# A change to a kernel

A Trainium2 kernel in raw Bass. Each change is traced through the code before it is run; then its result is given, and at the end why.

## The inputs

From the reference program:

~~~python
kernel_name = 'mk_decoder_preln_d1_seqx_r8_6490e1'
~~~

The reference program's inputs, by name, type and shape:

~~~text
x: float32 [16, 128, 256]
ctx_512: float32 [16, 128, 64]
L0_attn_Wr: float32 [256, 256]
L0_attn_br: float32 [256]
L0_attn_Wk: float32 [256, 256]
L0_attn_bk: float32 [256]
L0_attn_Wv: float32 [256, 256]
L0_attn_bv: float32 [256]
L0_attn_Wg: float32 [256, 256]
L0_attn_bg: float32 [256]
L0_attn_Wo: float32 [256, 256]
L0_attn_bo: float32 [256]
L0_attn_ln_g: float32 [256]
L0_attn_ln_b: float32 [256]
L0_attn_maa_k: float32 [256]
L0_attn_maa_v: float32 [256]
L0_attn_maa_r: float32 [256]
L0_attn_maa_g: float32 [256]
L0_attn_time_decay: float32 [32]
L0_attn_time_faaaa: float32 [32]
L0_xattn_Wq: float32 [256, 256]
L0_xattn_Wkv_expand: float32 [512, 64]
L0_xattn_Wout: float32 [256, 256]
L0_ffn_router_w: float32 [8, 256]
L0_ffn_w_gate: float32 [8, 256, 176]
L0_ffn_w_up: float32 [8, 256, 176]
L0_ffn_w_down: float32 [8, 176, 256]
L0_ffn_sw_gate: float32 [256, 704]
L0_ffn_sw_up: float32 [256, 704]
L0_ffn_sw_down: float32 [704, 256]
L0_ffn_shared_gate_w: float32 [256]
~~~

## The kernel

This version passes the check below. Parts that the changes do not touch are left out, as marked.

~~~python
from contextlib import ExitStack
import concourse.bass as bass
from concourse import mybir
F32 = mybir.dt.float32
F32R = mybir.dt.float32r
BF16 = mybir.dt.bfloat16
I32 = mybir.dt.int32
ALU = mybir.AluOpType
ACT = mybir.ActivationFunctionType
AX = mybir.AxisListType.X
P = 128
NEG = -1.0e30
def decoder_layer(nc, x, ctx_in, Wr, br, Wk, bk, Wv, bv, Wg, bg, Wo, bo, ln_g, ln_b,
                  maa_k, maa_v, maa_r, maa_g, time_decay, time_faaaa, Wq, Wkv, Wout,
                  router_w, w_gate, w_up, w_down, sw_gate, sw_up, sw_down, shared_gate_w, out):
    B, T, C = x.shape
    H = time_decay.shape[0]
    N = C // H
    L = ctx_in.shape[2]
    XH = 16
    XD = C // XH
    E, _, I = w_gate.shape
    SI = sw_gate.shape[1]
    KC = C // P
    GB = 4
    NG = B // GB
    GT = GB * T
    NR = E * I
    NF = NR + SI
    FB = -(-NF // P)
    FP = FB * P
    LN_EPS = 1e-5
    GN_EPS = 1e-5 * 64
    assert T == P and KC == 2 and GT == 512 and N == 8 and XD == 16 and NF - (FB - 1) * P == 64
    es = ExitStack()
    with es:
        def sb(name, shape, dt):
            return es.enter_context(nc.sbuf_tensor(name, shape, dt))
        def sem(name):
            return es.enter_context(nc.semaphore(name))
# ... lines 41 to 63 left out
        cols = sb("cols", [P, 9, KC], F32)
        BR, BK, BG, LNG, LNB, MR, MK, MV, MG = range(9)
        mhalf = sb("mhalf", [P, GB], F32)
        rev = sb("rev", [P, E], F32)
        AF = sb("AF", [P, 6216], F32)
        AR = sb("AR", [P, 5120], F32R)
# ... lines 70 to 75 left out
        headmean = sb("headmean", [P, P], F32)
        yc = sb("yc", [P, GT], F32)
# ... lines 78 to 87 left out
        def small(n, w):
            taken[0] += n * w
            return AF[:, taken[0] - n * w:taken[0]].rearrange("p (n w) -> p n w", n=n)
# ... lines 91 to 93 left out
        r_z, r_e, r_d, r_w = (small(GB, 2) for _ in range(4))
        cw, cr, cr2 = (small(GB, E + 1) for _ in range(3))
        def tokens(a):
            return AF[:, a:a + GB * C].rearrange("p (b c) -> p b c", b=GB)
        X = tokens(0)
        XX = AF[:, 0:1024].rearrange("p (k b t) -> p k b t", k=KC, b=GB)
        tok = tokens(1024)
        R0 = 2048
        xnT = AF[:, R0:R0 + KC * GB * (T + 1)].rearrange("p (k b t) -> p k b t", k=KC, b=GB)
        xm = AF[:, R0 + 1032:R0 + 2056].rearrange("p (s n) -> p s n", s=2)
        ring = AF[:, R0:R0 + 2048].rearrange("p (s n) -> p s n", s=4)
        gact = AF[:, 4104:5128].rearrange("p (k n) -> p k n", k=KC)
        xv = AF[:, 4104:5192].rearrange("p (b h d) -> p b h d", b=GB, h=XH)
        VW = 4 * N
        vpad = AF[:, 5192:6216].rearrange("p (s n) -> p s n", s=2)
        gn_tmp = ring[:, 3, :]
        def hl(a, n):
            return AR[:, a:a + 2 * n].rearrange("p (s n) -> p s n", s=2)
        mix = [hl(c * 1024, 512) for c in range(3)]
        rkst = [hl(3072 + n * 1024, 512) for n in range(2)]
        stage = [hl(2048 + n * 1024, 512) for n in range(2)]
        xT = AR[:, 0:2048].rearrange("p (s k n) -> p s k n", s=2, k=KC)
        cT = AR[0:L, 4096:5120].rearrange("p (s n) -> p s n", s=2)
        hT = [hl(2048 + s * 1024, 512) for s in range(2)]
        rbd = [AR[:, s * 2560:s * 2560 + 2048].rearrange("p (a j t) -> p a j t", a=4, j=4) for s in range(2)]
        kst4 = [AR[:, s * 2560 + 2048:s * 2560 + 2560].rearrange("p (a t) -> p a t", a=4) for s in range(2)]
        qst = [AR[:, s * 1024:s * 1024 + 512].rearrange("p (a t) -> p a t", a=4) for s in range(4)]
        kst = [AR[:, s * 1024 + 512:s * 1024 + 1024].rearrange("p (a t) -> p a t", a=4) for s in range(4)]
        rD = nc.dram_tensor("r_parts", (H, 4 * N, GT), F32, kind="Internal").ap()
        kD = nc.dram_tensor("k_parts", (H, 4 * N, GT), F32, kind="Internal").ap()
        qD = nc.dram_tensor("q_parts", (XH, 4 * XD, GT), F32, kind="Internal").ap()
        xkD = nc.dram_tensor("xk_parts", (XH, 4 * XD, GT), F32, kind="Internal").ap()
        PS = [es.enter_context(nc.psum_tensor(f"bank{i}", [P, 512], F32)) for i in range(8)]
# ... lines 127 to 163 left out
        rk_out = [sem("rk_out0"), sem("rk_out1")]
        v_ready = sem("v_ready")
        g_ready = sem("g_ready")
        vpad_zero = sem("vpad_zero")
        vpad_ready = sem("vpad_ready")
        rbd_zero = [sem("rbd_zero0"), sem("rbd_zero1")]
        wkv_in = [sem(f"wkv_in{s}") for s in range(2)]
        s_ready = sem("s_ready")
        pt_ready = sem("pt_ready")
        y_part = sem("y_part")
        y_copied = sem("y_copied")
        gn_mean = sem("gn_mean")
        gn_cent = sem("gn_cent")
        gn_sq = sem("gn_sq")
        gn_var = sem("gn_var")
        gn_eps = sem("gn_eps")
        gn_rstd = sem("gn_rstd")
        gn_scaled = sem("gn_scaled")
        y_gated = sem("y_gated")
        y_hi = sem("y_hi")
        y_lo = sem("y_lo")
        wo_ready = sem("wo_ready")
        xbo_ready = sem("xbo_ready")
        x1_ready = sem("x1_ready")
        ctx_turned = sem("ctx_turned")
        cT_hi = sem("cT_hi")
        cT_lo = sem("cT_lo")
        kp_ready = sem("kp_ready")
        vp_ready = sem("vp_ready")
        xv_one = sem("xv_one")
        xv_ready = sem("xv_ready")
        xT_hi = sem("xT_hi")
        xT_lo = sem("xT_lo")
# ... lines 197 to 220 left out
        c3_ready = sem("c3_ready")
        cw_turned = sem("cw_turned")
        cwT_ready = sem("cwT_ready")
        gate_ready = sem("gate_ready")
        up_ready = sem("up_ready")
        cwb_ready = sem("cwb_ready")
        silu_done = sem("silu_done")
        gu_done = sem("gu_done")
        h_done = sem("h_done")
        h_hi = sem("h_hi")
        h_lo = sem("h_lo")
        down_done = sem("down_done")
        x3_ready = sem("x3_ready")
        out_done = sem("out_done")
        PRIMED = 1
        R_EXP = 14
        R_STEPS = 25
        CONSTS = 4 + 4 + 3 + 1 + 3 * 4 + 1 + E + 3
        block = es.enter_context(nc.Block())
        SQ = [(Wr, wAh[:, 0], wAl[:, 0]), (Wk, wAh[:, 1], wAl[:, 1]), (Wv, wAh[:, 2], wAl[:, 2]),
              (Wg, wAh[:, 3], wAl[:, 3]), (Wo, wAh[:, 4], wAl[:, 4]),
              (Wq, wXh[:, 0], wXl[:, 0]), (Wout, wXh[:, 1], wXl[:, 1])]
        NSQ = len(SQ)
        def sq_raw(n):
            return AF[:, 4608 + (n % 2) * 512:5120 + (n % 2) * 512].rearrange("p (o i) -> p o i", o=KC)
        kv_raw = AF[:, 4352:4608].rearrange("p (o l) -> p o l", o=4)
        FW = []
        for hi_t, lo_t, we, ws in ((wGh, wGl, w_gate, sw_gate), (wUh, wUl, w_up, sw_up)):
            for k in range(KC):
                FW.append((hi_t[:, k, 0:NF], lo_t[:, k, 0:NF], NF,
                           [(0, NR, we[:, k * P:(k + 1) * P, :].rearrange("e p i -> p e i"), E),
                            (NR, NF, ws[k * P:(k + 1) * P, :], 0)]))
        wd = w_down.rearrange("e i h -> (e i) h")
        RB = NR // P
        SB = SI // P
# ... lines 256 to 259 left out
        NFW = len(FW)
        DMA_FW = [len(f[3]) for f in FW]
        def fw_raw(n):
            raw = AF[:, (n % 2) * NF:(n % 2) * NF + FW[n][2]]
            return raw.rearrange("p (j c) -> p j c", c=C) if len(FW[n][0].shape) == 3 else raw
        def fw_in(n):
            return 16 * sum(DMA_FW[m] for m in range(n % 2, n + 1, 2))
        tail_raw = AF[0:64, 4608:4608 + C]
        rw_raw = AF[0:E + 2, 5760:5760 + C]
        SMALL = 1 + 9 + 4 + 2
        @block.sync
        def _(sp):
            sp.dma_start(kv_raw, Wkv.rearrange("(o p) l -> p o l", p=P)).then_inc(small_in, 16)
            for n, v in ((BR, br), (BK, bk), (BG, bg), (LNG, ln_g), (LNB, ln_b), (MR, maa_r), (MK, maa_k), (MV, maa_v), (MG, maa_g)):
                with nc.allow_non_contiguous_dma(reason="256 values"):
                    sp.dma_start(cols[:, n, :], v.rearrange("(k p) -> p k", p=P)).then_inc(small_in, 16)
            sp.dma_start(td[:], time_decay.partition_broadcast(P)).then_inc(small_in, 16)
            sp.dma_start(tf[:], time_faaaa.partition_broadcast(P)).then_inc(small_in, 16)
# ... lines 278 to 300 left out
            with sp.Fori(0, NG) as g:
# ... lines 302 to 315 left out
                for u in range(8):
# ... lines 317 to 324 left out
                    for j in range(4):
                        src = bass.AP(rD.tensor, first + j * 32 * GT, [[GT, 32], [P * GT, 4], [1, T]])
                        sp.dma_start(rbd[s][32 * j:32 * j + 32, :, j, :].bitcast(F32), src).then_inc(wkv_in[s], 16)
                sp.wait_ge(y_part, g * 32 + 32)
                sp.dma_start(cx, ctx_in[bass.ds(g * GB, GB)].rearrange("b t c -> t b c")).then_inc(ctx_arrived, 16)
                for n in range(4):
# ... lines 331 to 350 left out
        def _(pool):
            done = [0]
            def made(ins):
                done[0] += 1
                ins.then_inc(consts, 1)
                pool.wait_ge(consts, done[0])
            for t in (ident, identb):
# ... lines 358 to 388 left out
            pool.wait_ge(dk_i, 1)
            pool.tensor_scalar(dist, dist, 0.0, None, ALU.max).then_inc(dk_p, 1)
            pool.wait_ge(dk_a, 1 + H)
            pool.affine_select(out=decay[:], in_=decay[:], compare_op=ALU.is_gt, fill=0.0, base=0,
# ... lines 393 to 399 left out
            for n in range(1, NFW, 2):
                pool.wait_ge(f_hi, n + 1)
                hi, lo, raw = FW[n][0], FW[n][1], fw_raw(n)
                pool.tensor_tensor(lo, raw, hi.bitcast(F32), ALU.subtract).then_inc(f_lo[1], 1)
            with pool.Fori(0, NG) as g:
                def layer_rstd(s):
                    pool.wait_ge(ln_mean, g * 12 + 4 * s + 4)
                    pool.sem_inc(waited_pool, 1)
                    pool.tensor_scalar(ve[:], mv[:, :, 1], LN_EPS, None, ALU.add).then_inc(ln_var, 1)
                    pool.wait_ge(ln_var, g * 3 + s + 1)
                    pool.tensor_tensor(rstd[:], ve[:], mhalf[:], ALU.pow).then_inc(ln_rstd, 1)
                layer_rstd(0)
                pool.wait_ge(x3_ready, g * 2 + PRIMED)
                pool.sem_inc(waited_pool, 1)
                pool.memset(AF[:, 5192:6216], 0.0).then_inc(vpad_zero, 1)
                pool.memset(xnT[:, :, :, 0:1], 0.0).then_inc(edge_zero, 1)
                for c in range(1, 8, 2):
                    pool.wait_ge(mix_hi, g * 8 + c + 1)
                    pool.tensor_tensor(mix[c % 3][:, 1, :], xm[:, c % 2, :], mix[c % 3][:, 0, :].bitcast(F32),
                                       ALU.subtract).then_inc(mix_lo[1], 1)
                pool.wait_ge(xres_in, g * 16 + 16)
                pool.tensor_tensor(X, X, boB[:].unsqueeze(1).to_broadcast([P, GB, C]), ALU.add).then_inc(xbo_ready, 1)
                pool.wait_ge(mix_used, g * 8 + 8)
                for m in range(2):
                    pool.wait_ge(rk_out[m], g * 128 + 128)
                pool.sem_inc(waited_pool, 1)
                pool.memset(AR[:, 2560:4608].bitcast(F32), 0.0).then_inc(rbd_zero[1], 2)
                for q in range(2):
                    pool.wait_ge(gn_eps, g * 2 + q + 1)
                    pool.tensor_tensor(gn_tmp, gn_tmp, mhalf[:, 0:1].to_broadcast([P, GT]), ALU.pow).then_inc(gn_rstd, 1)
                pool.wait_ge(y_lo, g * 2 + 2)
                pool.sem_inc(waited_pool, 1)
                pool.memset(xv[:, :, :, XD:XD + 1], 1.0).then_inc(xv_one, 1)
                pool.memset(c3, 0.0).then_inc(c3_zero, 1)
                layer_rstd(1)
                layer_rstd(2)
                for j in range(FB):
                    pool.wait_ge(h_hi, g * FB + j + 1)
                    pool.tensor_tensor(hT[j % 2][:, 1, :], ring[:, 2 + j % 2, :], hT[j % 2][:, 0, :].bitcast(F32),
                                       ALU.subtract).then_inc(h_lo, 1)
        @block.scalar
        def _(act):
            act.wait_ge(small_in, 16 * SMALL)
            act.activation(td[:], td[:], ACT.Exp).then_inc(dk_a, 1)
            act.wait_ge(dk_v, 2)
# ... lines 445 to 447 left out
            for n in range(NSQ):
                act.wait_ge(w_tp, n + 1)
                act.activation(SQ[n][1], PS[n % 2][:, :].rearrange("p (i o) -> p i o", i=KC), ACT.Copy).then_inc(w_hi, 1)
            act.wait_ge(w_tp, NSQ + 1)
            act.activation(wKh[:], PS[NSQ % 2][0:L, :], ACT.Copy).then_inc(w_hi, 1)
            act.wait_ge(w_tp, NSQ + 2)
            act.activation(wRh[:], PS[(NSQ + 1) % 2][:, 0:KC * (E + 2)].rearrange("p (k e) -> p k e", k=KC), ACT.Copy).then_inc(w_hi, 1)
            for n in range(NFW):
                act.wait_ge(f_in[n % 2], fw_in(n))
                act.activation(FW[n][0], fw_raw(n), ACT.Copy).then_inc(f_hi, 1)
            act.wait_ge(tail_in, 16)
            act.activation(wDh[0:64, FB - 1, :], tail_raw, ACT.Copy).then_inc(f_hi, 1)
            act.sem_inc(out_done, 16 * PRIMED)
            with act.Fori(0, NG) as g:
                act.wait_ge(xn_turned, g * 12 + 4 + PRIMED)
                act.activation(xnT[:, 0, :, 1:T + 1], PS[6][:, :].rearrange("p (b t) -> p b t", b=GB), ACT.Copy).then_inc(xnT_act, 1)
                def mix_part(c):
                    act.wait_ge(xm_ready, g * 8 + c + 1)
                    if c >= 3:
                        act.wait_ge(mix_used, g * 8 + c - 2)
                    act.activation(mix[c % 3][:, 0, :], xm[:, c % 2, :], ACT.Copy).then_inc(mix_hi, 1)
                def rk_part(n):
                    i, m = n // 2, n % 2
                    act.wait_ge(mix_used, g * 8 + 2 * i + 2)
                    if i:
                        act.wait_ge(rk_out[m], g * 128 + 64)
                    act.activation(rkst[m][:, 0, :], PS[2 * i + m][:, :], ACT.Identity,
                                   bias=cols[:, BR + i, m:m + 1]).then_inc(rk_hi, 1)
                for c in range(4):
                    mix_part(c)
# ... lines 478 to 482 left out
                rk_part(3)
                mix_part(6)
                mix_part(7)
                act.wait_ge(mix_used, g * 8 + 8)
                for m in range(2):
                    act.activation(gact[:, m, :], PS[2 + m][:, :], ACT.Silu, bias=cols[:, BG, m:m + 1]).then_inc(g_ready, 1)
                def pad_v(u):
                    half, b = u // 4, u % 4
                    if u == 0:
                        act.wait_ge(v_ready, g * 2 + 2)
                        act.wait_ge(vpad_zero, g + 1)
                    if u >= 2:
                        act.wait_ge(y_part, g * 32 + 4 * (u - 1))
                    act.activation(vpad[:, u % 2, :].rearrange("p (h n) -> p h n", n=VW)[:, :, 0:N],
                                   tok[:, b, half * P:(half + 1) * P].rearrange("p (h n) -> p h n", n=N), ACT.Copy).then_inc(vpad_ready, 1)
                def copy_y(q):
                    act.wait_ge(y_part, g * 32 + 16 * (q + 1))
                    if q:
                        act.wait_ge(y_gated, g * 2 + 1)
                    act.activation(yc[:], PS[4 + q][:, :], ACT.Copy).then_inc(y_copied, 1)
                def square_y(q):
                    act.wait_ge(gn_cent, g * 2 + q + 1)
                    act.activation(gn_tmp, yc[:], ACT.Square).then_inc(gn_sq, 1)
                def gated_hi(q):
                    act.wait_ge(y_gated, g * 2 + q + 1)
                    if q == 0:
                        act.wait_ge(s_ready, g * 32 + 28)
                    act.activation(xT[:, 0, q, :], gact[:, q, :], ACT.Copy).then_inc(y_hi, 1)
                for u in range(6):
                    pad_v(u)
                copy_y(0)
                pad_v(6)
                square_y(0)
                pad_v(7)
                gated_hi(0)
                copy_y(1)
                square_y(1)
                gated_hi(1)
                act.wait_ge(ctx_turned, g + 1)
                act.activation(cT[:, 0, :], PS[2][0:L, :], ACT.Copy).then_inc(cT_hi, 1)
                for m in range(2):
                    act.wait_ge(kp_ready, g * 2 + m + 1)
                    act.activation(stage[m][:, 0, :], PS[3 + m][:, :], ACT.Copy).then_inc(qk_hi, 1)
                act.wait_ge(xn_turned, g * 12 + 8 + PRIMED)
                for k in range(2):
                    act.activation(xT[:, 0, k, :], PS[6 + k][:, :], ACT.Copy).then_inc(xT_hi, 1)
                for m in range(2):
                    act.wait_ge(qp_ready, g * 2 + m + 1)
                    act.wait_ge(qk_out[m], g * 128 + 64)
                    act.activation(stage[m][:, 0, :], PS[m][:, :], ACT.Copy, scale=float(XD) ** -0.5).then_inc(qk_hi, 1)
                def turned_max(u):
                    act.wait_ge(nm_turned, g * 8 + u + 1)
                    act.activation(nmT[:, u % 2, :], PS[6 + u % 2][:, :].bitcast(BF16)[0:16, 0:P], ACT.Copy).then_inc(nmT_ready, 1)
                def exps(u):
                    for qd in (2 * u, 2 * u + 1):
                        act.wait_ge(t_ready, g * 16 + qd + 1)
                        if qd >= 4:
                            act.wait_ge(o_part, g * 16 + qd - 3)
                        act.activation(ring[:, qd % 4, :], PS[2 + qd % 2][:, :], ACT.Exp).then_inc(p_ready, 1)
                turned_max(0)
                for u in range(8):
# ... lines 544 to 547 left out
                for k in range(2):
                    act.activation(xT[:, 0, k, :], PS[6 + k][:, :], ACT.Copy).then_inc(yT_hi, 1)
                act.wait_ge(xn_turned, g * 12 + 12 + PRIMED)
                for k in range(2):
                    act.activation(xT[:, 0, k, :], PS[6 + k][:, :], ACT.Copy).then_inc(xT_hi, 1)
                act.wait_ge(r_step, g * R_STEPS + R_EXP)
                act.activation(r_e[:], r_z[:], ACT.Exp).then_inc(r_exp, 1)
                def silu(j):
                    act.wait_ge(gate_ready, g * FB + j + 1)
                    if j >= 2:
                        act.wait_ge(gu_done, g * FB + j - 1)
                    act.activation(ring[:, j % 2, :], PS[j % 2][:, :], ACT.Silu).then_inc(silu_done, 1)
                silu(0)
                silu(1)
                act.wait_ge(cw_turned, g + 1)
                act.activation(cwT, PS[5][:, :].bitcast(BF16)[0:96, 0:GT], ACT.Copy).then_inc(cwT_ready, 1)
                for j in range(FB):
                    act.wait_ge(h_done, g * FB + j + 1)
                    if j >= 2:
                        act.wait_ge(down_done, g * FB + j - 1)
                    act.activation(hT[j % 2][:, 0, :], ring[:, 2 + j % 2, :], ACT.Copy).then_inc(h_hi, 1)
                    if j + 2 < FB:
                        silu(j + 2)
# ... lines 571 to 573 left out
        def _(pe):
# ... lines 575 to 600 left out
            with pe.Fori(0, NG) as g:
                def three(out_ap, wh, wl, xh, xl, start, stop, skip=False):
                    mm(out_ap, wh, xh, start=start, stop=False, skip_group_check=skip)
                    mm(out_ap, wh, xl, start=False, stop=False, skip_group_check=skip)
                    return mm(out_ap, wl, xh, start=False, stop=stop, skip_group_check=skip)
                def turn_norm(s):
                    for b in range(GB):
                        pe.wait_ge(xn_ready, g * 12 + 4 * s + b + 1)
                        for k in range(KC):
                            last = nc.tensor.transpose(PS[6 + k][:, b * T:(b + 1) * T], tok[:, b, k * P:(k + 1) * P], ident[:])
                        last.then_inc(xn_turned, 1)
                pe.wait_ge(x3_ready, g * 2 + PRIMED)
                turn_norm(0)
                for i in range(4):
# ... lines 615 to 617 left out
                    for k in range(KC):
# ... lines 619 to 630 left out
                        else:
                            for m in range(2):
                                ms = slice(m * P, (m + 1) * P)
                                last = three(PS[base + m][:, :], wAh[:, i, k, ms], wAl[:, i, k, ms], hi, lo, k == 0, k == 1)
                        last.then_inc(mix_used, 1)
                def scores(p):
                    u, i = p // 4, p % 4
                    s = u % 2
                    if p == 0:
                        pe.wait_ge(v_ready, g * 2 + 2)
                        pe.wait_ge(g_ready, g * 2 + 2)
                    if p >= 4:
                        pe.wait_ge(pt_ready, g * 32 + p - 3)
                    if i == 0:
                        pe.wait_ge(wkv_in[s], g * 320 + 80 * (u // 2) + 80)
                    mm(PS[i][:, :], kst4[s][:, i, :], rbd[s][:, i, :, :], start=True, stop=True).then_inc(s_ready, 1)
                def mixed(p):
                    u, i = p // 4, p % 4
                    b, half = u % 4, u // 4
                    if i == 0:
                        pe.wait_ge(vpad_ready, g * 8 + u + 1)
                    pe.wait_ge(pt_ready, g * 32 + p + 1)
                    for j in range(4):
                        a = (4 * i + j) * VW - j * N
                        last = mm(PS[4 + half][32 * i:32 * i + 32, b * T:(b + 1) * T], vpad[:, u % 2, a:a + VW],
                                  ring[:, p % 3, j * T:(j + 1) * T], start=j == 0, stop=j == 3, skip_group_check=True)
                    last.then_inc(y_part, 1)
                def norm_mean(q):
                    pe.wait_ge(y_copied, g * 2 + q + 1)
                    mm(PS[6 + q][:, :], headmean[:], yc[:], start=True, stop=True).then_inc(gn_mean, 1)
                def norm_var(q):
                    pe.wait_ge(gn_sq, g * 2 + q + 1)
                    mm(PS[6 + q][:, :], headmean[:], gn_tmp, start=True, stop=True).then_inc(gn_var, 1)
                for p in range(32):
                    scores(p)
                    if p >= 2:
                        mixed(p - 2)
                    if p == 20:
                        norm_mean(0)
                    if p == 24:
                        norm_var(0)
                mixed(30)
                mixed(31)
                norm_mean(1)
                norm_var(1)
                def out_projection(wh, wl, done, hi_ready, lo_ready):
                    for b in range(GB):
                        t = slice(b * T, (b + 1) * T)
                        o = PS[b // 2][:, (b % 2) * C:(b % 2 + 1) * C]
                        for k in range(KC):
                            if b == 0:
                                pe.wait_ge(hi_ready, g * 2 + k + 1)
                                pe.wait_ge(lo_ready, g * 2 + k + 1)
                            mm(o, xT[:, 0, k, t], wh[:, k, :], start=(k == 0 and b % 2 == 0), stop=False, skip_group_check=True)
                            mm(o, xT[:, 0, k, t], wl[:, k, :], start=False, stop=False, skip_group_check=True)
                            last = mm(o, xT[:, 1, k, t], wh[:, k, :], start=False, stop=k == 1, skip_group_check=True)
                        if b % 2:
                            last.then_inc(done, 1)
                out_projection(wAh[:, 4], wAl[:, 4], wo_ready, y_hi, y_lo)
                pe.wait_ge(ctx_arrived, g * 16 + 16)
# ... lines 691 to 733 left out
                def turn_max(u):
                    pe.wait_ge(nm_step, g * 24 + 3 * u + 3)
                    if u >= 2:
                        pe.wait_ge(nmT_ready, g * 8 + u - 1)
                    nc.tensor.transpose(PS[6 + u % 2][:, :].bitcast(BF16)[0:16, 0:P], nm2[:, u % 2, :], identb[:]).then_inc(nm_turned, 1)
# ... lines 739 to 803 left out
                def gate_up(j):
                    js = slice(j * P, (j + 1) * P)
                    for bank, wh, wl, ready, used in ((PS[j % 2], wGh, wGl, gate_ready, silu_done),
                                                      (PS[2 + j % 2], wUh, wUl, up_ready, gu_done)):
                        if j >= 2:
                            pe.wait_ge(used, g * FB + j - 1)
                        for k in range(KC):
                            last = three(bank[:, :], wh[:, k, js], wl[:, k, js], xT[:, 0, k, :], xT[:, 1, k, :], k == 0, k == 1)
                        last.then_inc(ready, 1)
                def combine(j):
                    if j >= 2:
                        pe.wait_ge(h_done, g * FB + j - 1)
                    else:
                        pe.wait_ge(cwT_ready, g + 1)
                    mm(PS[4 + j % 2][:, :], selC[:, j * P:(j + 1) * P], cwT, start=True, stop=True).then_inc(cwb_ready, 1)
                def down(j):
                    pe.wait_ge(h_hi, g * FB + j + 1)
                    pe.wait_ge(h_lo, g * FB + j + 1)
                    hi, lo = hT[j % 2][:, 0, :], hT[j % 2][:, 1, :]
                    for b in range(GB):
                        t = slice(b * T, (b + 1) * T)
                        o = PS[6 + b // 2][:, (b % 2) * C:(b % 2 + 1) * C]
                        mm(o, hi[:, t], wDh[:, j, :], start=(j == 0 and b % 2 == 0), stop=False, skip_group_check=True)
                        mm(o, hi[:, t], wDl[:, j, :], start=False, stop=False, skip_group_check=True)
                        last = mm(o, lo[:, t], wDh[:, j, :], start=False, stop=j == FB - 1, skip_group_check=True)
                    last.then_inc(down_done, 1)
# ... lines 830 to 844 left out
        def _(dve):
            tt, ts, stt = nc.vector.tensor_tensor, nc.vector.tensor_scalar, nc.vector.scalar_tensor_tensor
            nc.vector.memset(rw_raw, 0.0).then_inc(dk_v, 1)
            dve.wait_ge(dk_a, 1)
            ts(td[:], td[:], 1.0e30, -1.0, ALU.min, ALU.mult).then_inc(dk_v, 1)
            for n in range(NSQ):
                dve.wait_ge(w_hi, n + 1)
                tt(SQ[n][2], PS[n % 2][:, :].rearrange("p (i o) -> p i o", i=KC), SQ[n][1].bitcast(F32), ALU.subtract).then_inc(w_lo, 1)
            dve.wait_ge(w_hi, NSQ + 1)
            tt(wKl[:], PS[NSQ % 2][0:L, :], wKh[:].bitcast(F32), ALU.subtract).then_inc(w_lo, 1)
            dve.wait_ge(w_hi, NSQ + 2)
            tt(wRl[:], PS[(NSQ + 1) % 2][:, 0:KC * (E + 2)].rearrange("p (k e) -> p k e", k=KC), wRh[:].bitcast(F32),
               ALU.subtract).then_inc(w_lo, 1)
            dve.wait_ge(dk_p, 2)
            for h in range(H):
                stt(decay[:, h, :], ident[:], tf[:, h:h + 1], decay[:, h, :], ALU.mult, ALU.add).then_inc(dk_v, 1)
            for n in range(0, NFW, 2):
                dve.wait_ge(f_hi, n + 1)
                tt(FW[n][1], fw_raw(n), FW[n][0].bitcast(F32), ALU.subtract).then_inc(f_lo[0], 1)
            dve.wait_ge(f_hi, NFW + 1)
            tt(wDl[0:64, FB - 1, :], tail_raw, wDh[0:64, FB - 1, :].bitcast(F32), ALU.subtract).then_inc(f_lo[0], 1)
            dve.wait_ge(dk_v, 2 + H)
            dve.wait_ge(consts, CONSTS)
            def pair(bank):
                return bank[:, :].rearrange("p (b c) -> p b c", b=2)
            dve.sem_inc(x3_ready, PRIMED)
            with dve.Fori(0, NG) as g:
                def layer_stats(s, src, lo=0, hi=GB):
                    for b in range(GB):
                        nc.vector.bn_stats(st[:, b, :], src[:, b, :]).then_inc(ln_stats, 1)
                    dve.wait_ge(ln_stats, g * 12 + 4 * s + GB)
                    dve.sem_inc(waited_dve, 1)
                    for b in range(GB):
                        nc.vector.bn_aggr(mv[:, b, :], st[:, b, :]).then_inc(ln_mean, 1)
                def layer_apply(s, src):
                    dve.wait_ge(ln_rstd, g * 3 + s + 1)
                    for b in range(GB):
                        ts(tok[:, b, :], src[:, b, :], mv[:, b, 0:1], rstd[:, b:b + 1], ALU.subtract, ALU.mult).then_inc(xn_ready, 1)
                dve.wait_ge(x_in, g * 16 + 16)
                layer_stats(0, tok)
# ... lines 885 to 889 left out
                dve.wait_ge(xnT_act, g + 1)
                tt(XX[:, 0], xnT[:, 0, :, 0:T], xnT[:, 0, :, 1:T + 1], ALU.subtract).then_inc(xx_ready, 1)
                dve.wait_ge(xnT_dve, g + 1)
                tt(XX[:, 1], xnT[:, 1, :, 0:T], xnT[:, 1, :, 1:T + 1], ALU.subtract).then_inc(xx_ready, 1)
                def mixed_input(c):
                    i, k = c // 2, c % 2
                    if c < 2:
                        dve.wait_ge(xx_ready, g * 2 + c + 1)
                    elif c % 2:
                        dve.wait_ge(mix_lo[1], g * 4 + c // 2)
                    else:
                        dve.wait_ge(mix_lo[0], g * 4 + c // 2)
                    stt(xm[:, c % 2, :].rearrange("p (b t) -> p b t", b=GB), XX[:, k], cols[:, MR + i, k:k + 1],
                        xnT[:, k, :, 1:T + 1], ALU.mult, ALU.add).then_inc(xm_ready, 1)
                def mixed_lo(c):
                    dve.wait_ge(mix_hi, g * 8 + c + 1)
                    tt(mix[c % 3][:, 1, :], xm[:, c % 2, :], mix[c % 3][:, 0, :].bitcast(F32), ALU.subtract).then_inc(mix_lo[0], 1)
                def rk_part(n):
                    i, m = n // 2, n % 2
                    dve.wait_ge(rk_hi, g * 4 + n + 1)
                    stt(rkst[m][:, 1, :], PS[2 * i + m][:, :], cols[:, BR + i, m:m + 1], rkst[m][:, 0, :].bitcast(F32),
                        ALU.add, ALU.subtract).then_inc(rk_lo, 1)
                mixed_input(0)
                mixed_input(1)
# ... lines 914 to 919 left out
                        rk_part(c - 2)
                        rk_part(c - 1)
                dve.wait_ge(mix_used, g * 8 + 6)
                for q in range(2):
                    tt(tok[:, 2 * q:2 * q + 2, :], pair(PS[q]), bvB[:].unsqueeze(1).to_broadcast([P, 2, C]), ALU.add).then_inc(v_ready, 1)
                dve.wait_ge(mix_used, g * 8 + 8)
                dve.sem_inc(waited_dve, 1)
                nc.vector.memset(AR[:, 0:2048].bitcast(F32), 0.0).then_inc(rbd_zero[0], 2)
                def weigh(p):
                    first = 16 * (p // 16) + 4 * (p % 4)
                    dve.wait_ge(s_ready, g * 32 + p + 1)
                    if p >= 3:
                        dve.wait_ge(y_part, g * 32 + p - 2)
                    tt(ring[:, p % 3, :].rearrange("p (j t) -> p j t", j=4), PS[p % 4][:, :].rearrange("p (j t) -> p j t", j=4),
                       decay[:, first:first + 4, :], ALU.mult).then_inc(pt_ready, 1)
                def center(q):
                    dve.wait_ge(gn_mean, g * 2 + q + 1)
                    tt(yc[:], yc[:], PS[6 + q][:, :], ALU.subtract).then_inc(gn_cent, 1)
                def add_eps(q):
                    dve.wait_ge(gn_var, g * 2 + q + 1)
                    ts(gn_tmp, PS[6 + q][:, :], GN_EPS, None, ALU.add).then_inc(gn_eps, 1)
                def scale_y(q):
                    dve.wait_ge(gn_rstd, g * 2 + q + 1)
                    stt(yc[:], yc[:], cols[:, LNG, q:q + 1], gn_tmp, ALU.mult, ALU.mult).then_inc(gn_scaled, 1)
                def gate_y(q):
                    dve.wait_ge(gn_scaled, g * 2 + q + 1)
                    stt(gact[:, q, :], yc[:], cols[:, LNB, q:q + 1], gact[:, q, :], ALU.add, ALU.mult).then_inc(y_gated, 1)
                def gated_lo(q):
                    dve.wait_ge(y_hi, g * 2 + q + 1)
                    tt(xT[:, 1, q, :], gact[:, q, :], xT[:, 0, q, :].bitcast(F32), ALU.subtract).then_inc(y_lo, 1)
                for p in range(32):
                    weigh(p)
                    if p == 21:
                        center(0)
                    if p == 25:
                        add_eps(0)
                    if p == 29:
                        scale_y(0)
                        gate_y(0)
                gated_lo(0)
                center(1)
                add_eps(1)
                scale_y(1)
                gate_y(1)
                gated_lo(1)
                dve.wait_ge(xbo_ready, g + 1)
                for q in range(2):
                    dve.wait_ge(wo_ready, g * 2 + q + 1)
                    tt(X[:, 2 * q:2 * q + 2, :], pair(PS[q]), X[:, 2 * q:2 * q + 2, :], ALU.add).then_inc(x1_ready, 1)
                dve.wait_ge(cT_hi, g + 1)
                tt(cT[:, 1, :], PS[2][0:L, :], cT[:, 0, :].bitcast(F32), ALU.subtract).then_inc(cT_lo, 1)
                dve.wait_ge(x1_ready, g * 2 + 2)
                layer_stats(1, X)
                for m in range(2):
                    dve.wait_ge(qk_hi, g * 4 + m + 1)
                    tt(stage[m][:, 1, :], PS[3 + m][:, :], stage[m][:, 0, :].bitcast(F32), ALU.subtract).then_inc(qk_lo, 1)
                dve.wait_ge(xv_one, g + 1)
                for q in range(2):
                    dve.wait_ge(vp_ready, g * 2 + q + 1)
                    nc.vector.tensor_copy(xv[:, 2 * q:2 * q + 2, :, 0:XD],
                                          PS[5 if q == 0 else 2][:, :].rearrange("p (b h d) -> p b h d", b=2, h=XH)).then_inc(xv_ready, 1)
                layer_apply(1, X)
                def norm_lo(s, done):
                    for k in range(2):
                        dve.wait_ge(xT_hi, g * 4 + 2 * (s - 1) + k + 1)
                        tt(xT[:, 1, k, :], PS[6 + k][:, :], xT[:, 0, k, :].bitcast(F32), ALU.subtract).then_inc(done, 1)
                norm_lo(1, xT_lo)
                for m in range(2):
                    dve.wait_ge(qk_hi, g * 4 + 2 + m + 1)
                    stt(stage[m][:, 1, :], PS[m][:, :], float(XD) ** -0.5, stage[m][:, 0, :].bitcast(F32), ALU.mult,
                        ALU.subtract).then_inc(qk_lo, 1)
                def maxima(u):
                    if u >= 2:
# ... lines 993 to 1000 left out
                    dve.wait_ge(nm_step, g * 24 + 3 * u + 1)
                    tt(nmr[:, u % 2, :], nm[:, u % 2, :], nm2[:, u % 2, 0:8], ALU.subtract).then_inc(nm_step, 1)
                    dve.wait_ge(nm_step, g * 24 + 3 * u + 2)
                    nc.vector.tensor_copy(nm2[:, u % 2, 8:16], nmr[:, u % 2, :]).then_inc(nm_step, 1)
                def attended(b):
                    dve.wait_ge(o_part, g * 16 + 4 * b + 4)
                    o = PS[4 + b % 2][:, 0:XH * (XD + 1)].rearrange("p (h d) -> p h d", h=XH)
                    nc.vector.reciprocal(rec[:, b % 2, :], o[:, :, XD]).then_inc(rec_ready, 1)
                    dve.wait_ge(rec_ready, g * 4 + b + 1)
                    tt(tok[:, b, :].rearrange("p (h d) -> p h d", h=XH), o[:, :, 0:XD], rec[:, b % 2, :].unsqueeze(2).to_broadcast([P, XH, XD]),
                       ALU.mult).then_inc(yo_ready, 1)
                for u in range(8):
                    maxima(u)
# ... lines 1014 to 1016 left out
                for k in range(2):
                    dve.wait_ge(yT_hi, g * 2 + k + 1)
                    tt(xT[:, 1, k, :], PS[6 + k][:, :], xT[:, 0, k, :].bitcast(F32), ALU.subtract).then_inc(yT_lo, 1)
                for q in range(2):
                    dve.wait_ge(wout_ready, g * 2 + q + 1)
                    tt(X[:, 2 * q:2 * q + 2, :], pair(PS[q]), X[:, 2 * q:2 * q + 2, :], ALU.add).then_inc(x2_ready, 1)
                dve.wait_ge(x2_ready, g * 2 + 2)
                layer_stats(2, X)
                layer_apply(2, X)
                norm_lo(2, xT_lo)
                steps = [0]
                def step(ins):
                    steps[0] += 1
                    ins.then_inc(r_step, 1)
                    dve.wait_ge(r_step, g * R_STEPS + steps[0])
                def over(a, n):
                    return a.unsqueeze(2).to_broadcast([P, GB, n])
# ... lines 1034 to 1063 left out
                for j in range(FB):
                    dve.wait_ge(silu_done, g * FB + j + 1)
                    dve.wait_ge(up_ready, g * FB + j + 1)
                    if j >= 2:
                        dve.wait_ge(h_lo, g * FB + j - 1)
                    tt(ring[:, 2 + j % 2, :], ring[:, j % 2, :], PS[2 + j % 2][:, :], ALU.mult).then_inc(gu_done, 1)
                    dve.wait_ge(cwb_ready, g * FB + j + 1)
                    dve.wait_ge(gu_done, g * FB + j + 1)
                    tt(ring[:, 2 + j % 2, :], ring[:, 2 + j % 2, :], PS[4 + j % 2][:, :], ALU.mult).then_inc(h_done, 1)
                dve.wait_ge(down_done, g * FB + FB)
                for q in range(2):
                    tt(X[:, 2 * q:2 * q + 2, :], pair(PS[6 + q]), X[:, 2 * q:2 * q + 2, :], ALU.add).then_inc(x3_ready, 1)
    return nc
INPUTS = ['x', 'ctx_512', 'L0_attn_Wr', 'L0_attn_br', 'L0_attn_Wk', 'L0_attn_bk', 'L0_attn_Wv', 'L0_attn_bv', 'L0_attn_Wg',
# ... lines 1078 to 1081 left out
def kernel(**inputs):
# ... lines 1083 to 1087 left out
    for name in INPUTS:
        a = np.ascontiguousarray(inputs[name])
        arrays[f"in_{name}"] = a
        args.append(nc.dram_tensor(f"in_{name}", a.shape, mybir.dt.from_np(a.dtype), kind="ExternalInput").ap())
    shape = inputs['x'].shape
    args.append(nc.dram_tensor("out_x", shape, F32, kind="ExternalOutput").ap())
# ... lines 1094 to 1097 left out
~~~

## The check

Each version is built for the chip and then run in the instruction-level simulator with its race detector on. The run must end, and the outputs must be finite and agree with the reference within bounds. A version can fail by a data race, a semaphore race, a deadlock, NaN or inf, wrong values, a read of memory that it has not written, or a refusal by the build. The simulator fills memory that was never written with NaN and refuses most reads of bytes that still belong to an earlier tile.

## Change 1, to the kernel above

~~~diff
--- before.py
+++ after.py
@@ -106,7 +106,8 @@
         xv = AF[:, 4104:5192].rearrange("p (b h d) -> p b h d", b=GB, h=XH)
         VW = 4 * N
         vpad = AF[:, 5192:6216].rearrange("p (s n) -> p s n", s=2)
-        gn_tmp = ring[:, 3, :]
+        QT = GT // 2
+        gn_x, gn_y = ring[:, 3, 0:QT], ring[:, 3, QT:GT]
         def hl(a, n):
             return AR[:, a:a + 2 * n].rearrange("p (s n) -> p s n", s=2)
         mix = [hl(c * 1024, 512) for c in range(3)]
@@ -176,9 +177,7 @@
         gn_cent = sem("gn_cent")
         gn_sq = sem("gn_sq")
         gn_var = sem("gn_var")
-        gn_eps = sem("gn_eps")
-        gn_rstd = sem("gn_rstd")
-        gn_scaled = sem("gn_scaled")
+        gn_step = sem("gn_step")
         y_gated = sem("y_gated")
         y_hi = sem("y_hi")
         y_lo = sem("y_lo")
@@ -233,6 +232,7 @@
         x3_ready = sem("x3_ready")
         out_done = sem("out_done")
         PRIMED = 1
+        GN_STEPS = 13
         R_EXP = 14
         R_STEPS = 25
         CONSTS = 4 + 4 + 3 + 1 + 3 * 4 + 1 + E + 3
@@ -424,9 +424,6 @@
                     pool.wait_ge(rk_out[m], g * 128 + 128)
                 pool.sem_inc(waited_pool, 1)
                 pool.memset(AR[:, 2560:4608].bitcast(F32), 0.0).then_inc(rbd_zero[1], 2)
-                for q in range(2):
-                    pool.wait_ge(gn_eps, g * 2 + q + 1)
-                    pool.tensor_tensor(gn_tmp, gn_tmp, mhalf[:, 0:1].to_broadcast([P, GT]), ALU.pow).then_inc(gn_rstd, 1)
                 pool.wait_ge(y_lo, g * 2 + 2)
                 pool.sem_inc(waited_pool, 1)
                 pool.memset(xv[:, :, :, XD:XD + 1], 1.0).then_inc(xv_one, 1)
@@ -495,28 +492,37 @@
                         act.wait_ge(y_part, g * 32 + 4 * (u - 1))
                     act.activation(vpad[:, u % 2, :].rearrange("p (h n) -> p h n", n=VW)[:, :, 0:N],
                                    tok[:, b, half * P:(half + 1) * P].rearrange("p (h n) -> p h n", n=N), ACT.Copy).then_inc(vpad_ready, 1)
-                def copy_y(q):
-                    act.wait_ge(y_part, g * 32 + 16 * (q + 1))
-                    if q:
-                        act.wait_ge(y_gated, g * 2 + 1)
-                    act.activation(yc[:], PS[4 + q][:, :], ACT.Copy).then_inc(y_copied, 1)
-                def square_y(q):
-                    act.wait_ge(gn_cent, g * 2 + q + 1)
-                    act.activation(gn_tmp, yc[:], ACT.Square).then_inc(gn_sq, 1)
+                def copy_y(e):
+                    act.wait_ge(y_part, g * 32 + 8 * (e + 1))
+                    if e >= 2:
+                        act.wait_ge(y_gated, g * 4 + e - 1)
+                    h = slice((e % 2) * QT, (e % 2 + 1) * QT)
+                    act.activation(yc[:, h], PS[4 + e // 2][:, h], ACT.Copy).then_inc(y_copied, 1)
+                def square_y(e):
+                    act.wait_ge(gn_cent, g * 4 + e + 1)
+                    if e:
+                        act.wait_ge(y_gated, g * 4 + e)
+                    act.activation(gn_x, yc[:, (e % 2) * QT:(e % 2 + 1) * QT], ACT.Square).then_inc(gn_sq, 1)
                 def gated_hi(q):
-                    act.wait_ge(y_gated, g * 2 + q + 1)
+                    act.wait_ge(y_gated, g * 4 + 2 * q + 2)
                     if q == 0:
                         act.wait_ge(s_ready, g * 32 + 28)
                     act.activation(xT[:, 0, q, :], gact[:, q, :], ACT.Copy).then_inc(y_hi, 1)
-                for u in range(6):
+                for u in range(4):
                     pad_v(u)
                 copy_y(0)
-                pad_v(6)
                 square_y(0)
-                pad_v(7)
-                gated_hi(0)
+                pad_v(4)
+                pad_v(5)
                 copy_y(1)
                 square_y(1)
+                pad_v(6)
+                pad_v(7)
+                copy_y(2)
+                square_y(2)
+                gated_hi(0)
+                copy_y(3)
+                square_y(3)
                 gated_hi(1)
                 act.wait_ge(ctx_turned, g + 1)
                 act.activation(cT[:, 0, :], PS[2][0:L, :], ACT.Copy).then_inc(cT_hi, 1)
@@ -655,24 +661,24 @@
                         last = mm(PS[4 + half][32 * i:32 * i + 32, b * T:(b + 1) * T], vpad[:, u % 2, a:a + VW],
                                   ring[:, p % 3, j * T:(j + 1) * T], start=j == 0, stop=j == 3, skip_group_check=True)
                     last.then_inc(y_part, 1)
-                def norm_mean(q):
-                    pe.wait_ge(y_copied, g * 2 + q + 1)
-                    mm(PS[6 + q][:, :], headmean[:], yc[:], start=True, stop=True).then_inc(gn_mean, 1)
-                def norm_var(q):
-                    pe.wait_ge(gn_sq, g * 2 + q + 1)
-                    mm(PS[6 + q][:, :], headmean[:], gn_tmp, start=True, stop=True).then_inc(gn_var, 1)
+                def norm_mean(e):
+                    pe.wait_ge(y_copied, g * 4 + e + 1)
+                    mm(PS[6 + e % 2][:, 0:QT], headmean[:], yc[:, (e % 2) * QT:(e % 2 + 1) * QT], start=True, stop=True).then_inc(gn_mean, 1)
+                def norm_var(e):
+                    pe.wait_ge(gn_sq, g * 4 + e + 1)
+                    mm(PS[6 + e % 2][:, 0:QT], headmean[:], gn_x, start=True, stop=True).then_inc(gn_var, 1)
                 for p in range(32):
                     scores(p)
                     if p >= 2:
                         mixed(p - 2)
-                    if p == 20:
-                        norm_mean(0)
-                    if p == 24:
-                        norm_var(0)
+                    if p >= 10 and p % 8 == 2:
+                        norm_mean((p - 10) // 8)
+                    if p >= 12 and p % 8 == 4:
+                        norm_var((p - 12) // 8)
                 mixed(30)
                 mixed(31)
-                norm_mean(1)
-                norm_var(1)
+                norm_mean(3)
+                norm_var(3)
                 def out_projection(wh, wl, done, hi_ready, lo_ready):
                     for b in range(GB):
                         t = slice(b * T, (b + 1) * T)
@@ -932,35 +938,54 @@
                         dve.wait_ge(y_part, g * 32 + p - 2)
                     tt(ring[:, p % 3, :].rearrange("p (j t) -> p j t", j=4), PS[p % 4][:, :].rearrange("p (j t) -> p j t", j=4),
                        decay[:, first:first + 4, :], ALU.mult).then_inc(pt_ready, 1)
-                def center(q):
-                    dve.wait_ge(gn_mean, g * 2 + q + 1)
-                    tt(yc[:], yc[:], PS[6 + q][:, :], ALU.subtract).then_inc(gn_cent, 1)
-                def add_eps(q):
-                    dve.wait_ge(gn_var, g * 2 + q + 1)
-                    ts(gn_tmp, PS[6 + q][:, :], GN_EPS, None, ALU.add).then_inc(gn_eps, 1)
-                def scale_y(q):
-                    dve.wait_ge(gn_rstd, g * 2 + q + 1)
-                    stt(yc[:], yc[:], cols[:, LNG, q:q + 1], gn_tmp, ALU.mult, ALU.mult).then_inc(gn_scaled, 1)
-                def gate_y(q):
-                    dve.wait_ge(gn_scaled, g * 2 + q + 1)
-                    stt(gact[:, q, :], yc[:], cols[:, LNB, q:q + 1], gact[:, q, :], ALU.add, ALU.mult).then_inc(y_gated, 1)
+                def center(e):
+                    h = slice((e % 2) * QT, (e % 2 + 1) * QT)
+                    dve.wait_ge(gn_mean, g * 4 + e + 1)
+                    tt(yc[:, h], yc[:, h], PS[6 + e % 2][:, 0:QT], ALU.subtract).then_inc(gn_cent, 1)
+                def norm_step(e, n):
+                    q, h = e // 2, slice((e % 2) * QT, (e % 2 + 1) * QT)
+                    gn_t = PS[6 + e % 2][:, QT:GT]
+                    if n == 0:
+                        dve.wait_ge(gn_var, g * 4 + e + 1)
+                        ins = ts(gn_x, PS[6 + e % 2][:, 0:QT], GN_EPS, None, ALU.add)
+                    else:
+                        dve.wait_ge(gn_step, g * (4 * GN_STEPS) + e * GN_STEPS + n)
+                        if n == 1:
+                            ins = ts(gn_y.bitcast(I32), gn_x.bitcast(I32), 1, None, ALU.logical_shift_right)
+                        elif n == 2:
+                            ins = ts(gn_y.bitcast(I32), gn_y.bitcast(I32), -1.0, float(0x5F3759DF), ALU.mult, ALU.add)
+                        elif n == 12:
+                            ins = stt(yc[:, h], yc[:, h], cols[:, LNG, q:q + 1], gn_y, ALU.mult, ALU.mult)
+                        elif n % 3 == 0:
+                            ins = stt(gn_t, gn_y, -0.5, gn_x, ALU.mult, ALU.mult)
+                        elif n % 3 == 1:
+                            ins = tt(gn_t, gn_t, gn_y, ALU.mult)
+                        else:
+                            ins = stt(gn_y, gn_t, 1.5, gn_y, ALU.add, ALU.mult)
+                    ins.then_inc(gn_step, 1)
+                def gate_y(e):
+                    q, h = e // 2, slice((e % 2) * QT, (e % 2 + 1) * QT)
+                    dve.wait_ge(gn_step, g * (4 * GN_STEPS) + (e + 1) * GN_STEPS)
+                    stt(gact[:, q, h], yc[:, h], cols[:, LNB, q:q + 1], gact[:, q, h], ALU.add, ALU.mult).then_inc(y_gated, 1)
                 def gated_lo(q):
                     dve.wait_ge(y_hi, g * 2 + q + 1)
                     tt(xT[:, 1, q, :], gact[:, q, :], xT[:, 0, q, :].bitcast(F32), ALU.subtract).then_inc(y_lo, 1)
+                def norm_steps(e, n0, n1):
+                    for n in range(n0, n1):
+                        norm_step(e, n)
+                    if n1 == GN_STEPS:
+                        gate_y(e)
                 for p in range(32):
                     weigh(p)
-                    if p == 21:
-                        center(0)
-                    if p == 25:
-                        add_eps(0)
-                    if p == 29:
-                        scale_y(0)
-                        gate_y(0)
+                    if p >= 11 and p % 8 == 3:
+                        center((p - 11) // 8)
+                    e, r = (p - 13) // 8, (p - 13) % 8
+                    if p >= 13 and r < 5:
+                        norm_steps(e, 3 * r, min(3 * r + 3, GN_STEPS))
+                norm_steps(2, 9, GN_STEPS)
+                center(3)
                 gated_lo(0)
-                center(1)
-                add_eps(1)
-                scale_y(1)
-                gate_y(1)
+                norm_steps(3, 0, GN_STEPS)
                 gated_lo(1)
                 dve.wait_ge(xbo_ready, g + 1)
                 for q in range(2):
~~~

### Trace

1. The hunks in order.
- `gn_tmp` becomes `gn_x = ring[:,3,0:256]` and `gn_y = ring[:,3,256:512]`.
- `gn_eps`, `gn_rstd`, `gn_scaled` are replaced by `gn_step`; `GN_STEPS = 13`.
- The Pool `pow` loop and its `gn_eps` waits are removed.
- ACT: `copy_y` and `square_y` work on quarters e = 0..3, in a new order among the `pad_v` calls.
- PE: `norm_mean(e)` and `norm_var(e)` write `PS[6+e%2][:,0:256]`, at p = 10, 18, 26 and p = 12, 20, 28; e = 3 follows the loop.
- DVE: `center(e)` at p = 11, 19, 27; a 13-step inverse square root with `gn_t = PS[6+e%2][:,256:512]`; then `gate_y(e)`.

2. DVE schedule. `r = (p-13)%8`, and steps run for r < 5 with ranges 0-3, 3-6, 6-9, 9-12, 12-13.
- e = 0: p = 13..17, with `gate_y(0)` after `weigh(17)`.
- e = 1: p = 21..25, with `gate_y(1)` after `weigh(25)`.
- e = 2: p = 29, 30, 31 give steps 0..8; `norm_steps(2, 9, 13)` finishes them. e = 3 runs whole.
- Total 52 per group, equal to `4 * GN_STEPS`. Step n waits for `e*13+n`, the count after step n-1. `y_gated`, `gn_mean`, `gn_var`, `gn_cent`, `gn_sq`, `y_copied` each gain 4 per group, matching the `g * 4` terms.

3. Does a cycle form for e = 0? ACT order: `pad_v(0..3)`, `copy_y(0)`, `square_y(0)`, `pad_v(4)`. `pad_v(3)` and `copy_y(0)` wait `y_part >= 8`, from `mixed(7)` at PE trip p = 9. At p = 10 PE issues `mixed(8)` (`vpad_ready >= 3`, met), then `norm_mean(0)`. `center(0)` follows `weigh(11)`, which needs `s_ready >= 12` and `y_part >= 9`; `scores(11)` needs only `pt_ready >= 8`. `norm_var(0)` at p = 12 follows `mixed(10)`, which needs `pt_ready >= 11`. DVE step 0 follows `weigh(13)`, needing `s_ready >= 14`, issued after `norm_var(0)`, which depends only on `center(0)`. The chain runs through.

4. The same for e = 1. `pad_v(4)` waits `y_part >= 12`, `pad_v(5)` and `copy_y(1)` wait 16, from `mixed(15)` at p = 17. At p = 18 `mixed(16)` needs `vpad_ready >= 5`, already given. `square_y(1)` waits `gn_cent >= 2` (after `weigh(19)`: `s_ready >= 20`, `y_part >= 17`) and `y_gated >= 1` (after `weigh(17)`). `norm_var(1)` sits at p = 20. `mixed(20)` at p = 22 needs `pad_v(5)`, issued earlier. `pad_v(6)` waits `y_part >= 20` (p = 21) and is needed by `mixed(24)` at p = 26. Each wait is met by an earlier trip.

5. e = 2 and 3. `pad_v(7)` and `copy_y(2)` wait `y_part >= 24` (p = 25); `copy_y(2)` also `y_gated >= 1`. `norm_mean(2)` is at p = 26, `center(2)` after `weigh(27)` (`s_ready >= 28`, `y_part >= 25`). `square_y(2)` waits `y_gated >= 2`, after `weigh(25)`. `norm_var(2)` is at p = 28. `gated_hi(0)` waits `y_gated >= 2`, `s_ready >= 28`. `copy_y(3)` waits `y_part >= 32`, `y_gated >= 2`. `center(3)` follows `gate_y(2)`; `square_y(3)` waits `y_gated >= 3`. `gated_lo(0)` needs `y_hi >= 1`, given before `copy_y(3)`. No deadlock appears.

6. SBUF reuse. `square_y(e)` overwrites `gn_x` after `y_gated >= e`; `gate_y(e-1)` waited on all 13 steps, so its readers are done. Step 0 rewrites `gn_x` after `gn_var`, which the reading matmul increments. Step 1 rewrites `gn_y` behind `gn_var(e)`, `gn_sq(e)`, `y_gated >= e`. `copy_y(2)` overwrites `yc[:,0:256]` after `gate_y(0)`, `copy_y(3)` the other half after `gate_y(1)`. `gn_y` is written at step 1 and `gn_t` at step 3 before their first reads. `gated_hi(0)` writes AR 0:512, part of `rbd[0]`, last read by `scores(27)`; `s_ready >= 28` covers it. `gated_lo(0)` writes AR 1024:1536 behind `y_hi`.

7. Banks 6 and 7. `norm_mean(2)` writes bank 6 behind `y_copied >= 3`, hence `y_gated >= 1`, after all DVE use of bank 6 for e = 0. `norm_mean(1)` writes bank 7, unused by e = 0. `norm_mean(3)` is behind `y_gated >= 2`. `norm_var(e)` is behind `gn_cent` through `gn_sq`. `gn_t` is fp32 and each step takes one PSUM input, both legal for VectorE. These banks are clean.

8. Banks 4 and 5: does a quarter copy meet PE writes of the other quarter? `copy_y(0)` reads `PS[4][:,0:256]` on all 128 partitions once `y_part >= 8`. `mixed(8)` has u = 2, i = 0, b = 2, half = 0, and writes `PS[4][0:32, 256:384]`. Its waits are `vpad_ready >= 3` and `pt_ready >= 9`. `pad_v(2)` precedes `copy_y(0)` on ACT, and `weigh(8)` waits only `s_ready >= 9` and `y_part >= 6`. PE's wait on `y_copied >= 1` is in `norm_mean(0)`, issued after `mixed(8)` in the trip p = 10. `copy_y(0)` for its part does not wait for `y_part >= 9`. Nothing orders the ACT read of bank 4, quadrant 0, against the four matmuls writing bank 4, quadrant 0. The Trainium skill, page "PSUM — Partial Sum Buffer", states that two engines on one bank and quadrant collide even at disjoint columns, and that guarding must go by bank and quadrant. Both sides are released by `mixed(7)` completing, with only `pad_v(3)` ahead of the copy, so overlap is likely as well as permitted. In the passing code `copy_y(0)` waited for `y_part >= 16`, when PE had moved to bank 5.

9. The pattern repeats: `copy_y(2)` reads `PS[5][:,0:256]` at `y_part >= 24`, while `mixed(24)` writes `PS[5][0:32, 256:384]` before `norm_mean(2)` at p = 26. `mixed(9)` and later are behind `y_copied >= 1` and are ordered. `copy_y(1)` and `copy_y(3)` read banks that PE has finished.

10. Arithmetic. Step 1 shifts int32 bits. Step 2 computes `0x5F3759DF - i` in the fp32 ALU, inexact above 2^24 by about 128 units in the bit pattern, harmless for a seed. Steps 3-11 give `t = -0.5·y·x·y`, `y = (t+1.5)·y`, three times, which takes a 3.4% seed error to fp32 level. Whether an immediate of 1 is accepted for a shift on int32 views is not shown by the printed lines; no finding rests on it.

11. The removed Pool block carried only `gn_eps` waits. The next Pool line, `pool.wait_ge(y_lo, g * 2 + 2)`, still guards the `xv` memset over `gact`.

12. Weighing. Counts, deadlock checks, SBUF reuse and numerics close. The unordered pair on bank 4 in step 8 exists on every schedule, in the first group, ahead of its twin on bank 5. A build refusal of the integer steps would come earlier but has no support in the code shown. The bytes are disjoint, so a pass remains possible if only addresses are compared. The forecast is a data race in the form of a PSUM bank conflict.

Verdict before the run: it fails with a data race (chance of passing: 17 in 100).

### Result

The version failed with a data race.

~~~text
PsumBankConflict: PSUM bank conflict (core 0): Activation READ(bank4) and the earlier PE WRITE(bank4) both use PSUM bank 4, partitions 0-31, and nothing orders them: the earlier instruction is PE instruction #149 and engine Activation is only synchronized with PE instructions through #144.
Prior Instruction I-1345 :  PE Matmult out=[dt.float32@bank4_set+256:[[512, 32], [1, 128]]] in=[dt.float32@AF_set+3456:[[6216, 128], [1, 128]], dt.float32@AF_set+5264:[[6216, 128], [1, 32]]] start_tensor_calc=False stop_tensor_calc=True tile_size=(128, 32) tile_position=(0, 0)  update:S[y_part]++1
Current Instruction I-724 : ACT Activation wait:S[y_part]>=R[Activation_tmp_719] out=[dt.float32@yc_set:[[512, 128], [1, 256]]] in=[dt.float32@bank4_set:[[512, 128], [1, 256]], 0, 1, 0] func=ActivationFunctionType.Copy  update:S[y_copied]++1
~~~

## Trying a fix

Step 8 found this fault. The Activation READ(bank4) is `copy_y(0)`; I-1345, into columns 256 to 383 on partitions 0-31, fits the last matmul of `mixed(8)`. The repair makes PE wait for the copy before `mixed(8)`, and before `mixed(24)` for the bank 5 twin of step 9.

~~~diff
--- before.py
+++ after.py
@@ -656,4 +656,6 @@
                     if i == 0:
                         pe.wait_ge(vpad_ready, g * 8 + u + 1)
+                    if p % 16 == 8:
+                        pe.wait_ge(y_copied, g * 4 + p // 8)
                     pe.wait_ge(pt_ready, g * 32 + p + 1)
                     for j in range(4):
~~~

`p // 8` gives 1 and 3, the counts after `copy_y(0)` and `copy_y(2)`. Those copies need only `y_part >= 8` and `y_part >= 24`, which `mixed(7)` and `mixed(23)` supply, plus `y_gated >= 1` for the second, so no cycle forms. Later increments of `y_copied` need later `y_part` counts. Banks 6 and 7 look ordered. The remaining risk is a value or a refusal in the integer seed steps, which the race may have hidden. Chance of passing: 85 in 100.

The patched version passed the check.

The run confirms that the race is gone and that no second fault hid behind it in the simulator; the patched version was not run on a chip. The patch cures the fault. PE already made the same wait one call later, in `norm_mean(0)` and `norm_mean(2)`, so what it gives up is the overlap of `copy_y(0)` with `mixed(8)` and of `copy_y(2)` with `mixed(24)`, which is the conflict itself. The twin wait was never tested alone. "Those copies need only" is too narrow: `copy_y(2)` also follows `square_y(1)`, which waits for `gn_cent`. The race could not have hidden a refusal by the build, because the failing version had been built before it ran; only a wrong value or a fault later in the run could have been hidden. By the same reasoning, issuing `norm_mean` before `mixed(p - 2)` would also order the pair; this was not run.

## Why change 1 failed

The rule comes from the Trainium skill, "PSUM — Partial Sum Buffer": two engines on one bank and quadrant collide even at disjoint columns. The original kernel was protected because `copy_y` waited for `16 * (q + 1)`, when the whole bank was finished.

A chip would be harmed when the two accesses overlap: that page reports status 1004 and wrong data for colliding readers.

The trace in hindsight. Step 8 decided it and named the reported pair. Step 8 is wrong in one detail that its finding does not need: the completion of `mixed(7)` releases the copy, but `mixed(8)` has no wait on it and only comes after it in PE's queue, behind `scores(10)`. Another false detail is in step 7, "each step takes one PSUM input": steps 0, 4, 5, 7, 8, 10 and 11 take one, and the other six take none. Its conclusion on legality stands. The twin fault of step 9, `copy_y(2)` against `mixed(24)`, was not reported; the patched version orders it by the same wait, with count 3. Step 10's doubt about the shift is settled for the build and the simulator, which accepted it; the chip is not run. Steps 3 to 5 skipped the `wkv_in` waits of `scores`, whose producer is partly left out.

To carry over. When a PSUM evacuation is split so that part of a bank is read earlier, check which matmuls can still write the same bank and quadrant at that semaphore count. Disjoint columns do not separate the two engines.
